# A change to a kernel

A Trainium2 kernel in raw Bass. Each change is traced through the code before it is run; then its result is given, and at the end why.

## The inputs

From the reference program:

~~~python
kernel_name = 'mk_early_fusion_d1_tok_img768_r4_8e5db4'
~~~

The reference program's inputs, by name, type and shape:

~~~text
x: float32 [2, 3, 64, 64]
txt: float32 [2, 32, 192]
L0_tok_W0: float32 [64, 48]
L0_tok_b0: float32 [64]
L0_tok_W1: float32 [64, 192]
L0_tok_b1: float32 [64]
L0_tok_W2: float32 [64, 768]
L0_tok_b2: float32 [64]
L0_tok_Wf: float32 [192, 192]
L0_tok_bf: float32 [192]
L0_tok_idx0: int32 [4096]
L0_tok_idx1: int32 [1024]
L0_tok_idx2: int32 [256]
L0_attn_qkv_w: float32 [192, 576]
L0_attn_qkv_b: float32 [576]
L0_attn_proj_w: float32 [192, 192]
L0_attn_proj_b: float32 [192]
L0_attn_fc1_w: float32 [192, 768]
L0_attn_fc1_b: float32 [768]
L0_attn_fc2_w: float32 [768, 192]
L0_attn_fc2_b: float32 [192]
L0_attn_ln1_w: float32 [192]
L0_attn_ln1_b: float32 [192]
L0_attn_ln2_w: float32 [192]
L0_attn_ln2_b: float32 [192]
L0_ffn_gate_w: float32 [32, 192]
L0_ffn_W1: float32 [32, 192, 512]
L0_ffn_b1: float32 [32, 512]
L0_ffn_W2: float32 [32, 512, 512]
L0_ffn_b2: float32 [32, 512]
L0_ffn_W3: float32 [32, 512, 64]
L0_ffn_b3: float32 [32, 64]
L0_ffn_Wl: float32 [32, 64, 192]
L0_ffn_bl: float32 [32, 192]
~~~

## The kernel

This version passes the check below. Parts that the changes do not touch are left out, as marked.

~~~python
from contextlib import ExitStack
import concourse.bass as bass
from concourse import mybir
ALU = mybir.AluOpType
ACT = mybir.ActivationFunctionType
AX_X = mybir.AxisListType.X
F32 = mybir.dt.float32
BF16 = mybir.dt.bfloat16
I32 = mybir.dt.int32
U32 = mybir.dt.uint32
NBATCH, CH, IMG = 2, 3, 64
TXT = 32
EMB = 64
D = 192
NIMG = IMG * IMG // 16
NTOK = NIMG + TXT
HEAD = 16
HID = 768
E = 32
EHID, BOT = 512, 64
LEVELS = ((1, 5, 6), (2, 3, 24), (4, 1, 96))
TC = 96
NC = NBATCH * NTOK // TC
CPB = NTOK // TC
NT = NBATCH * NTOK
DH = D // 2
SLOTS = 128
MAXB = 2 * NT // SLOTS + E
SHARED = 11520
WBUF = 4
NUMBER, ACTIVE, SPENT, EXPERT, SLOT = range(5)
NQ = 42
GROUPS = [(4 * g, min(4, NQ - 4 * g)) for g in range(11)]
PAIRS = [(2 * i, 0 if i < 16 else 1 if i < 20 else 2) for i in range(21)]
def dram_views(a):
    x = a["x"]
    v = {}
    v["x0"] = x.rearrange("b c y (h w) -> (y h) (b c) w", h=2)
    v["x1"] = x.rearrange("b c (p i) (h w) -> h p (b c) i w", i=2, h=4)
    v["x2"] = x.rearrange("b c (p i) (h w) -> h p (b c) i w", i=4, h=8)
    v["i0"] = a["L0_tok_idx0"].rearrange("(t p g) -> p t g", t=2, p=128)
    v["i1"] = a["L0_tok_idx1"].rearrange("(p k) -> p k", k=8)
    v["i2"] = a["L0_tok_idx2"].rearrange("(p k) -> p k", k=2)
    return v
def column(ap):
    return ap.rearrange("(n o) -> n o", o=1)
def row(ap):
    return ap.rearrange("(o n) -> o n", o=1)
def fusion_kernel(nc, a, out):
    rows = nc.dram_tensor("expert_rows", [(MAXB + 3) * SLOTS, D], F32, kind="Internal").ap()
    dv = dram_views(a)
    out_chunks = out.rearrange("b (c p) d -> (b c) p d", p=TC)
    with ExitStack() as ctx:
        def sb(name, shape, dt=F32):
            return ctx.enter_context(nc.sbuf_tensor(name, shape, dt))
        def sem(name):
            return ctx.enter_context(nc.semaphore(name))
# ... lines 58 to 60 left out
            def carve(name, shape):
                n = 1
                for k in shape[1:]:
                    n *= k
                at[0] += n
                assert at[0] <= SHARED, name
                v = shared[0:shape[0], at[0] - n:at[0]]
                if len(shape) == 3:
                    return v.rearrange("p (a b) -> p a b", b=shape[2])
                return v.rearrange("p (a b c) -> p a b c", b=shape[2], c=shape[3]) if len(shape) == 4 else v
# ... lines 71 to 73 left out
        bank = [ctx.enter_context(nc.psum_tensor(f"bank{i}", [128, 512], F32)) for i in range(8)]
# ... lines 75 to 79 left out
        minus_half = sb("minus_half", [128, NC])
        hat1 = early("hat1", [128, NBATCH, NIMG]); hat2 = sb("hat2", [32, NBATCH, NIMG])
        hat_t = early("hat_t", [128, NBATCH, NIMG])
        off1 = sb("off1", [128, NBATCH]); off2 = sb("off2", [32, NBATCH])
        x0 = early("x0", [128, 6, 32]); x1 = early("x1", [128, 6, 2, 16]); x2 = early("x2", [128, 6, 4, 8])
        x1r = early("x1r", [128, 24, 8]); x2r = early("x2r", [128, 96, 2])
        idx = sb("idx", [128, NQ], I32); hi_i = sb("hi_i", [128, NQ], I32); lo_i = sb("lo_i", [128, NQ], I32)
        hi_bf = sb("hi_bf", [128, NQ], BF16); lo_f = sb("lo_f", [128, NQ])
# ... lines 88 to 97 left out
        tb = sb("tb", [EMB, 3]); bf_bc = sb("bf_bc", [TC, D])
        f0T = early("f0T", [48, 512]); f12T = early("f12T", [96, 4, 128])
        y0T = early("y0T", [EMB, 512]); y1T = sb("y1T", [EMB, 128]); y2T = sb("y2T", [EMB, 32])
        g1 = sb("g1", [128, D]); g2 = sb("g2", [32, D])
        h3 = late("h3", [TC, NC, D]); x2t = late("x2t", [TC, NC, D]); xT = late("xT", [DH + 1, 2, NT])
        h1T = late("h1T", [128, 6, NT])
        h = sb("h", [TC, NC, D]); an = sb("an", [TC, NC, D]); norm = sb("norm", [TC, NC, D])
        stats = sb("stats", [TC, NC, 6]); mv = sb("mv", [TC, NC, 2])
        var_e = sb("var_e", [TC, NC]); r1 = sb("r1", [TC, NC]); r2 = sb("r2", [TC, NC]); r12 = sb("r12", [TC, NC])
        rt = sb("rt", [TC, NC])
        qT = attn("qT", [DH, 2, NT]); oT = attn("oT", [DH + 1, 2, NT])
        qe = attn("qe", [DH, 2, NTOK]); ke = attn("ke", [TC, 2, D])
        kt = attn("kt", [TC, NC, D]); vt = attn("vt", [TC, NC, 2, DH + 1])
        kv = attn("kv", [DH, 4, DH]); ks = attn("ks", [DH, 4, DH]); ksum = sb("ksum", [DH, 4])
        den = attn("den", [DH, 2, NTOK])
        qkv_w = sb("qkv_w", [DH + 1, 2, 3 * D]); proj_w = sb("proj_w", [DH + 1, 2, D])
        fc1_w = sb("fc1_w", [DH, 2, HID]); fc2_w = sb("fc2_w", [128, 6, D])
        fc1_b = sb("fc1_b", [128, 6]); fc2_bc = sb("fc2_bc", [TC, D])
        lnw = sb("lnw", [DH, 4, 2])
        sc = routing("sc", [TC, NC, E]); sm = sb("sm", [TC, NC]); top = sb("top", [TC, NC, 8])
        topi = sb("topi", [TC, NC, 8], U32); topf = sb("topf", [TC, NC, 2]); tw = sb("tw", [TC, NC, 2])
        tws = sb("tws", [TC, NC]); oneh = routing("oneh", [TC, 2, NC, E]); sel = routing("sel", [TC, NC, E])
        cnt = routing("cnt", [TC, NC, E]); pre = routing("pre", [TC, NC + 1, E]); rank = routing("rank", [TC, NC, E])
        place = routing("place", [TC, NC, E]); placed = routing("placed", [TC, NC, E])
        dest_f = sb("dest_f", [TC, NC, 2]); dest = sb("dest", [TC, NC, 2], I32)
        blk_i = sb("blk_i", [TC, E], I32); blk = sb("blk", [TC, 2, E])
        cum = sb("cum", [TC, 2, 2, E]); before = sb("before", [TC, 2, E]); due = sb("due", [TC, E])
        part = sb("part", [128, 1]); facts = sb("facts", [TC, 4, E]); fact = sb("fact", [TC, 4])
        table = sb("table", [1, 5, TC], I32); total = sb("total", [1, 2], I32); total_f = sb("total_f", [1, 2])
        ew1 = sb("ew1", [DH + 1, WBUF, 2, EHID]); ew2 = sb("ew2", [128, WBUF, 4, EHID]); ew3 = sb("ew3", [128, WBUF, 4 * BOT])
        ewl = sb("ewl", [BOT + 1, WBUF, D]); eb2 = sb("eb2", [128, WBUF, EHID])
        zero = sb("zero", [SLOTS, D])
        bx = sb("bx", [SLOTS, D]); bxT = sb("bxT", [DH + 1, 2, SLOTS]); bh1 = sb("bh1", [SLOTS, EHID]); bh1T = sb("bh1T", [128, 4, SLOTS])
        bpre = sb("bpre", [SLOTS, EHID]); bh2 = sb("bh2", [SLOTS, EHID]); bh2T = sb("bh2T", [128, 4, SLOTS])
        bw3 = sb("bw3", [128, 4 * BOT]); bzT = sb("bzT", [BOT + 1, SLOTS]); by = sb("by", [SLOTS, D])
        base = an
        picked_y = h1T[0:TC, :, 0:2 * D].rearrange("p c (k d) -> p c k d", k=2)
        s_x = sem("x_loaded"); s_x12 = sem("x12_loaded"); s_idx = sem("idx_loaded")
        s_tw = sem("token_weights_loaded"); s_aw = sem("attn_weights_loaded"); s_txt = sem("text_loaded")
        s_id = sem("identity_built"); s_cst = sem("constants_built"); s_off = sem("hat_offsets_built")
        s_wT = sem("weights_turned"); s_wTc = sem("turned_weights_copied")
        s_hi = sem("hi_ready"); s_bc = sem("hi_spread"); s_hot = sem("hi_onehot_ready"); s_gat = sem("pair_gathered")
        s_pick = sem("pair_picked"); s_xr = sem("x_reordered"); s_hatp = sem("hat_position"); s_hat = sem("hats_built")
        s_fT = sem("features_turned"); s_fTc = sem("features_copied"); s_y = sem("levels_done"); s_yc = sem("levels_copied")
        s_g = sem("level_fused"); s_gc = sem("level_fused_copied"); s_h = sem("h_summed"); s_hc = sem("h_ready")
        s_st = sem("stats_ready"); s_r = sem("rstd_ready"); s_n = sem("normed"); s_nT = sem("normed_turned")
        s_xT = sem("xT_ready"); s_q = sem("q_done"); s_qe = sem("q_exp"); s_qc = sem("q_ready")
        s_kv = sem("kv_done"); s_ke = sem("k_exp"); s_vc = sem("v_ready"); s_kc = sem("k_ready")
        s_kvs = sem("kv_summed"); s_kvc = sem("kv_ready"); s_o = sem("attn_out"); s_oc = sem("attn_out_ready")
        s_pr = sem("proj_done"); s_x2 = sem("x2_ready"); s_base = sem("base_ready")
        s_f1 = sem("fc1_done"); s_f1c = sem("fc1_ready"); s_f2 = sem("fc2_done"); s_h3 = sem("h3_ready")
        s_lg = sem("logits_done"); s_mx = sem("logits_shifted"); s_ex = sem("exp_done"); s_sel = sem("selected")
        s_rk = sem("ranks_done"); s_sched = sem("schedule_ready"); s_bzo = sem("ones_row_set")
        s_dest = sem("row_numbers_ready"); s_fact = sem("facts_ready"); s_tab = sem("tables_spread")
        s_sc = sem("tokens_scattered"); s_xl = sem("block_loaded"); s_xt = sem("block_turned"); s_xc = sem("block_x_ready")
        s_kl = sem("expert_loaded"); s_w1 = sem("block_w1_done"); s_h1 = [sem(f"block_h1_half_{g}") for g in range(2)]
        s_t1 = sem("block_h1_turned"); s_h1T = [sem(f"block_h1T_half_{g}") for g in range(2)]
# ... lines 155 to 161 left out
        s_dc = sem("vector_chain"); s_pc = sem("pool_chain"); s_ac = sem("scalar_chain"); s_ones = sem("ones_rows")
        block = ctx.enter_context(nc.Block())
        def lookup(eng, t, at, lo, hi):
            return eng.value_load(table[0:1, t, bass.ds(at, 1)], min_val=lo, max_val=hi)
        def blocks(eng):
            return eng.value_load(total[0:1, 0:1], min_val=2, max_val=MAXB)
        def chained(eng, s):
            count = [0]
            def link(ins):
                count[0] += 1
                ins.then_inc(s, 1)
                eng.wait_ge(s, count[0])
            return link
        def load_expert(sp, k, s):
            e = lookup(sp, ACTIVE, k, 0, E - 1)
            def at(name):
                return a[name][bass.ds(e, 1)]
            sp.dma_start(ew1[0:DH, s, :, :], at("L0_ffn_W1").rearrange("o (k p) h -> p (o k) h", p=DH)).then_inc(s_ew[s], 16)
            sp.dma_start(ew1[DH:DH + 1, s, 1, :], at("L0_ffn_b1")).then_inc(s_ew[s], 16)
            sp.dma_start(ew2[:, s, :, :], at("L0_ffn_W2").rearrange("o (k p) h -> p (o k) h", p=128)).then_inc(s_ew[s], 16)
            sp.dma_start(eb2[:, s, :], at("L0_ffn_b2").to_broadcast([128, EHID])).then_inc(s_ew[s], 16)
            sp.dma_start(ew3[:, s, :].rearrange("p (k h) -> p k h", k=4),
                         at("L0_ffn_W3").rearrange("o (k p) h -> p (o k) h", p=128)).then_inc(s_ew[s], 16)
            sp.dma_start(ewl[0:BOT, s, :], at("L0_ffn_Wl").rearrange("o p h -> (o p) h")).then_inc(s_ew[s], 16)
            sp.dma_start(ewl[BOT:BOT + 1, s, :], at("L0_ffn_bl")).then_inc(s_ew[s], 16)
        @block.sync
        def _(sp):
            sp.dma_start(idx[:, 0:32].rearrange("p (t g) -> p t g", t=2), dv["i0"]).then_inc(s_idx, 16)
            sp.dma_start(idx[:, 32:40], dv["i1"]).then_inc(s_idx, 16)
            sp.dma_start(idx[:, 40:42], dv["i2"]).then_inc(s_idx, 16)
            sp.dma_start(x0[:, :, :], dv["x0"]).then_inc(s_x, 16)
            for i in range(4):
                for bc in range(6):
                    sp.dma_start(x1[i:128:4, bc, :, :], dv["x1"][i, :, bc]).then_inc(s_x12, 16)
            for i in range(8):
                for bc in range(6):
                    sp.dma_start(x2[i:128:8, bc, :, :], dv["x2"][i, :, bc]).then_inc(s_x12, 16)
            sp.wait_ge(s_zero, 1)
            sp.dma_start(rows.rearrange("(k p) d -> p k d", p=SLOTS),
                         zero[:, :].unsqueeze(1).to_broadcast([SLOTS, MAXB + 3, D])).then_inc(s_zd, 16)
            sp.wait_ge(s_sched, 1)
            rounds = sp.value_load(total[0:1, 1:2], min_val=1, max_val=E // WBUF)
            def tell_loaded(s, loads):
                sp.wait_ge(s_ew[s], loads)
                sp.nop(nofuse=True).then_inc(s_kl, 1)
            with sp.Fori(0, rounds) as i:
                for j in range(WBUF):
                    k = sp.snap(i * WBUF + j)
                    sp.wait_ge(s_wl, lookup(sp, SPENT, k, 1, MAXB + 1))
                    sp.nop(nofuse=True)
                    load_expert(sp, k, (j + 1) % WBUF)
                    if j:
                        tell_loaded(j, i * 112 + 112)
                tell_loaded(0, i * 112 + 112)
            for c in range(NC):
                sp.wait_ge(s_fin, c + 1)
                sp.dma_start(out_chunks[c], an[:, c, :]).then_inc(s_out, 16)
            sp.wait_ge(s_out, 16 * NC)
        @block.gpsimd
        def _(pool):
            link = chained(pool, s_pc)
            link(pool.memset(ident[:, :], 0.0))
            link(pool.affine_select(out=ident[:, :], in_=ident[:, :], compare_op=ALU.not_equal, fill=1.0, base=0,
                                    pattern=[[-1, 128]], channel_multiplier=1))
            pool.tensor_copy(ident_bf[:, :], ident[:, :]).then_inc(s_id, 1)
            pool.iota(neg_part[:, :], [[0, 1]], base=0, channel_multiplier=-1,
                      allow_small_or_imprecise_dtypes=True).then_inc(s_id, 1)
            pool.iota(iota_slot[:, :], [[1, E]], base=0, channel_multiplier=0,
                      allow_small_or_imprecise_dtypes=True).then_inc(s_id, 1)
            pool.iota(hat_t[:, :, :], [[0, NBATCH], [1, NIMG]], base=0, channel_multiplier=0,
                      allow_small_or_imprecise_dtypes=True).then_inc(s_off, 1)
            pool.iota(off1[:, :], [[64, NBATCH]], base=0, channel_multiplier=-1,
                      allow_small_or_imprecise_dtypes=True).then_inc(s_off, 1)
            pool.iota(off2[:, :], [[16, NBATCH]], base=0, channel_multiplier=-1,
                      allow_small_or_imprecise_dtypes=True).then_inc(s_off, 1)
            pool.memset(ones[:, :], 1.0).then_inc(s_cst, 1)
# ... lines 238 to 252 left out
            for i in range(3):
                pool.dma_start(tb[:, i:i + 1], column(a[f"L0_tok_b{i}"])).then_inc(s_tw, 16)
            pool.dma_start(bf_bc[:, :], row(a["L0_tok_bf"]).to_broadcast([TC, D])).then_inc(s_tw, 16)
            for b in range(NBATCH):
                pool.dma_start(h[TC - TXT:TC, CPB * b + CPB - 1, :], a["txt"][b]).then_inc(s_txt, 16)
            pool.dma_start(qkv_w[0:DH, :, :], a["L0_attn_qkv_w"].rearrange("(k p) n -> p k n", p=DH)).then_inc(s_aw, 16)
# ... lines 259 to 266 left out
            for k in range(6):
                pool.dma_start(fc1_b[:, k:k + 1], column(a["L0_attn_fc1_b"][k * 128:(k + 1) * 128])).then_inc(s_aw, 16)
            pool.dma_start(fc2_bc[:, :], row(a["L0_attn_fc2_b"]).to_broadcast([TC, D])).then_inc(s_aw, 16)
            pool.wait_ge(s_st, 1)
            link(pool.tensor_scalar(var_e[:, :], mv[:, :, 1], 1e-5, None, ALU.add))
            link(pool.tensor_tensor(r1[:, :], var_e[:, :], minus_half[0:TC, :], ALU.pow))
            link(pool.tensor_tensor(rt[:, :], r1[:, :], r1[:, :], ALU.mult))
            link(pool.tensor_tensor(rt[:, :], rt[:, :], mv[:, :, 1], ALU.mult))
            link(pool.tensor_scalar(rt[:, :], rt[:, :], 1e-8, None, ALU.add))
            link(pool.tensor_tensor(r2[:, :], rt[:, :], minus_half[0:TC, :], ALU.pow))
            pool.tensor_tensor(r12[:, :], r1[:, :], r2[:, :], ALU.mult).then_inc(s_r, 1)
            pool.wait_ge(s_r, 1)
            for t in (oT, xT):
# ... lines 280 to 283 left out
            pool.wait_ge(s_st, 2)
            link(pool.tensor_scalar(var_e[:, :], mv[:, :, 1], 1e-8, None, ALU.add))
            pool.tensor_tensor(r1[:, :], var_e[:, :], minus_half[0:TC, :], ALU.pow).then_inc(s_r, 1)
            pool.wait_ge(s_aw, 16 * 21)
            for c in range(NC):
                link(pool.tensor_tensor(base[:, c, :], h[:, c, :], x2t[:, c, :], ALU.add))
                pool.tensor_tensor(base[:, c, :], base[:, c, :], fc2_bc[:, :], ALU.add).then_inc(s_base, 1)
            pool.wait_ge(s_st, 3)
            link(pool.tensor_scalar(var_e[:, :], mv[:, :, 1], 1e-5, None, ALU.add))
            pool.tensor_tensor(r1[:, :], var_e[:, :], minus_half[0:TC, :], ALU.pow).then_inc(s_r, 1)
            pool.wait_ge(s_dest, 1)
            pool.wait_ge(s_zd, 16)
            for c in range(NC):
                for k in range(2):
                    pool.indirect_dma_start(out=rows[:, :], out_offset=bass.IndirectOffsetOnAxis(ap=dest[:, c, k:k + 1], axis=0),
                                            in_=norm[:, c, :], in_offset=None).then_inc(s_sc, 16)
            pool.wait_ge(s_sc, 16 * 2 * NC)
            def load_block(b1):
                pool.dma_start(bx[:, :], rows[bass.ds(b1 * SLOTS, SLOTS), :]).then_inc(s_xl, 16)
            def store_block(b1):
                pool.wait_ge(s_by, b1 + 1)
                pool.nop(nofuse=True)
                pool.dma_start(rows[bass.ds(b1 * SLOTS, SLOTS), :], by[:, :]).then_inc(s_ys, 16)
                pool.wait_ge(s_ys, b1 * 16)
                pool.nop(nofuse=True).then_inc(s_yfree, 1)
            pool.nop(nofuse=True).then_inc(s_yfree, 1)
            nb = blocks(pool)
            load_block(1)
            for b1 in (1, 2):
                pool.wait_ge(s_xt, b1)
                load_block(b1 + 1)
            with pool.Fori(1, nb) as b1:
                pool.wait_ge(s_xt, b1 + 2)
                pool.nop(nofuse=True)
                load_block(b1 + 3)
                store_block(b1)
            store_block(nb)
            for c in range(NC):
                for k in range(2):
                    pool.indirect_dma_start(out=picked_y[:, c, k, :], out_offset=None, in_=rows[:, :],
                                            in_offset=bass.IndirectOffsetOnAxis(ap=dest[:, c, k:k + 1], axis=0)
                                            ).then_inc(s_pk, 16)
        @block.vector
        def _(dve):
            link = chained(dve, s_dc)
            dve.memset(zero[:, :], 0.0).then_inc(s_zero, 1)
            dve.wait_ge(s_idx, 48)
            for (at, n), bits in zip(((0, 32), (32, 8), (40, 2)), (5, 3, 1)):
                dve.tensor_scalar(hi_i[:, at:at + n], idx[:, at:at + n], bits, None, ALU.logical_shift_right)
                last = dve.tensor_scalar(lo_i[:, at:at + n], idx[:, at:at + n], (1 << bits) - 1, None, ALU.bitwise_and)
            link(last)
            dve.tensor_copy(hi_bf[:, :], hi_i[:, :]).then_inc(s_hi, 1)
            link(dve.tensor_copy(lo_f[:, :], lo_i[:, :]))
            dve.wait_ge(s_id, 3)
            for l, (at, n) in enumerate(((0, 32), (32, 8), (40, 2))):
                w = 1 << LEVELS[l][1]
                last = dve.tensor_tensor(lo_mask[l][:, :, :], iota_lo[:, 0:w].unsqueeze(1).to_broadcast([128, n, w]),
                                         lo_f[:, at:at + n].unsqueeze(2).to_broadcast([128, n, w]), ALU.is_equal)
            link(last)
            dve.tensor_scalar(part[:, :], neg_part[:, :], -1.0, None, ALU.mult)
            dve.wait_ge(s_off, 3)
            for l, (t, n) in enumerate(((hat1, 64), (hat2, 16))):
                p = t.shape[0]
                link(dve.tensor_scalar(t[:, :, :], hat_t[0:p, :, :], n / NIMG, 0.5 * n / NIMG - 0.5, ALU.mult, ALU.add))
                dve.tensor_scalar(t[:, :, :], t[:, :, :], 0.0, float(n - 1), ALU.max, ALU.min).then_inc(s_hatp, 1)
            for i, (q, l) in enumerate(PAIRS):
                f, w = LEVELS[l][2], 1 << LEVELS[l][1]
# ... lines 351 to 353 left out
                link(dve.tensor_tensor(tmp, bank[6 + i % 2][:, 0:384].rearrange("p (k f w) -> p k f w", k=2, w=w),
                                       lo_mask[l][:, q0:q0 + 2, :].unsqueeze(2).to_broadcast([128, 2, f, w]), ALU.mult))
                dst = feat[l][:, :, :].rearrange("p b (k f) -> p k b f", f=f // 2)[:, q0:q0 + 2]
                src = picked[:, i % 2, :].rearrange("p (k b f w) -> p k b f w", k=2, b=2, w=w)
                dve.tensor_reduce(dst, src, AX_X, ALU.add).then_inc(s_pick, 1)
            dve.wait_ge(s_fT, 2)
            dve.tensor_copy(f12T[:, :, :], bank[1][0:96, :].rearrange("p (a q) -> p a q", a=4)).then_inc(s_fTc, 1)
# ... lines 361 to 375 left out
            def normalise(dst, src, scale, c):
                return dve.tensor_scalar(dst[:, c, :], src[:, c, :], mv[:, c, 0:1], scale[:, c:c + 1],
                                         ALU.subtract, ALU.mult)
            def turned(first, k_lnw):
                for k in range(2):
                    for b in range(NBATCH):
                        i = 2 * k + b
                        dve.wait_ge(s_nT, first + i + 1)
                        dst = xT[0:DH, k, b * NTOK:(b + 1) * NTOK]
                        if k_lnw is None:
                            ins = dve.tensor_copy(dst, bank[i][0:DH, 0:NTOK])
                        else:
                            ins = dve.tensor_scalar(dst, bank[i][0:DH, 0:NTOK], lnw[:, k_lnw, k:k + 1],
                                                    lnw[:, k_lnw + 1, k:k + 1], ALU.mult, ALU.add)
                        ins.then_inc(s_xT, 1)
            dve.wait_ge(s_r, 1)
# ... lines 392 to 411 left out
            kvp = bank[2][0:DH, 0:4 * (DH + 1)].rearrange("p (g n) -> p g n", g=4)
            dve.tensor_tensor(kv[:, :, :], kvp[:, :, 0:DH], heads[:, :].unsqueeze(1).to_broadcast([DH, 4, DH]), ALU.mult).then_inc(s_kvc, 1)
            link(dve.tensor_copy(ksum[:, :], kvp[:, :, DH]))
            dve.tensor_tensor(ks[:, :, :], heads[:, :].unsqueeze(1).to_broadcast([DH, 4, DH]),
                              ksum[:, :].unsqueeze(2).to_broadcast([DH, 4, DH]), ALU.mult).then_inc(s_kvc, 1)
            for i in range(4):
                b, m = i // 2, i % 2
                dve.wait_ge(s_o, i + 1)
                link(dve.reciprocal(den[:, i % 2, :], bank[6 + i % 2][0:DH, 0:NTOK]))
                dve.tensor_tensor(oT[0:DH, m, b * NTOK:(b + 1) * NTOK], bank[4 + i % 2][0:DH, 0:NTOK], den[:, i % 2, :],
                                  ALU.mult).then_inc(s_oc, 1)
            for c in range(NC):
                dve.wait_ge(s_pr, c + 1)
# ... lines 425 to 448 left out
            lg = bank[4][0:TC, 0:NC * E].rearrange("p (c e) -> p c e", c=NC)
            link(dve.tensor_reduce(sm[:, :], lg, AX_X, ALU.max))
            dve.tensor_tensor(sc[:, :, :], lg, sm[:, :].unsqueeze(2).to_broadcast([TC, NC, E]), ALU.subtract).then_inc(s_mx, 1)
            dve.wait_ge(s_ex, 1)
            link(dve.tensor_reduce(sm[:, :], sc[:, :, :], AX_X, ALU.add))
            link(dve.reciprocal(sm[:, :], sm[:, :]))
            link(dve.tensor_tensor(sc[:, :, :], sc[:, :, :], sm[:, :].unsqueeze(2).to_broadcast([TC, NC, E]), ALU.mult))
            for c in range(NC):
                last = dve.max(top[:, c, :], sc[:, c, :])
# ... lines 458 to 462 left out
            for k in range(2):
                last = dve.tensor_tensor(oneh[:, k, :, :], iota_slot[0:TC, 0:E].unsqueeze(1).to_broadcast([TC, NC, E]),
                                         topf[:, :, k:k + 1].to_broadcast([TC, NC, E]), ALU.is_equal)
            link(last)
            ins = dve.tensor_tensor(sel[:, :, :], oneh[:, 0, :, :], oneh[:, 1, :, :], ALU.add)
            ins.then_inc(s_sel, 1)
            link(dve.tensor_tensor(tws[:, :], top[:, :, 0], top[:, :, 1], ALU.add))
            link(dve.tensor_scalar(tws[:, :], tws[:, :], 1e-20, None, ALU.add))
            link(dve.reciprocal(tws[:, :], tws[:, :]))
            link(dve.tensor_tensor(tw[:, :, :], top[:, :, 0:2], tws[:, :].unsqueeze(2).to_broadcast([TC, NC, 2]), ALU.mult))
            dve.wait_ge(s_rk, 1)
            link(dve.tensor_copy(cnt[:, :, :], bank[5][0:TC, 0:NC * E].rearrange("p (c e) -> p c e", c=NC)))
            link(dve.memset(pre[:, 0, :], 0.0))
            for c in range(NC):
                link(dve.tensor_tensor(pre[:, c + 1, :], pre[:, c, :], cnt[:, c, :], ALU.add))
            link(dve.tensor_tensor(rank[:, :, :], bank[5][0:TC, NC * E:2 * NC * E].rearrange("p (c e) -> p c e", c=NC),
                                   pre[:, 0:NC, :], ALU.add))
            link(dve.tensor_scalar(due[:, :], pre[:, NC, :], float(SLOTS - 1), None, ALU.add))
            link(dve.tensor_copy(blk_i[:, :], due[:, :]))
            link(dve.tensor_scalar(blk_i[:, :], blk_i[:, :], SLOTS.bit_length() - 1, None, ALU.logical_shift_right))
            dve.tensor_scalar(blk[:, 1, :], pre[:, NC, :], 0.0, None, ALU.is_gt)
            link(dve.tensor_copy(blk[:, 0, :], blk_i[:, :]))
            link(dve.tensor_copy(cum[:, 0, :, :], blk[:, :, :]))
            at, step = 0, 1
            while step < E:
                dve.tensor_copy(cum[:, 1 - at, :, 0:step], cum[:, at, :, 0:step])
                link(dve.tensor_tensor(cum[:, 1 - at, :, step:E], cum[:, at, :, step:E], cum[:, at, :, 0:E - step], ALU.add))
                at, step = 1 - at, 2 * step
            upto = cum[:, at, :, :]
            link(dve.tensor_tensor(before[:, :, :], upto, blk[:, :, :], ALU.subtract))
            link(dve.tensor_scalar(due[:, :], before[:, 1, :], float(WBUF), None, ALU.add))
            for t, (limit, count) in enumerate(((before[:, 0, :], blk[:, 1, :]), (upto[:, 1, :], ones[0:TC, 0:E]),
                                                (due[:, :], blk[:, 0, :]), (before[:, 0, :], ones[0:TC, 0:E]))):
                last = dve.scalar_tensor_tensor(out=facts[:, t, :], in0=limit, scalar=part[0:TC, 0:1], in1=count,
                                                op0=ALU.is_le, op1=ALU.mult)
            link(last)
            link(dve.tensor_reduce(fact[:, :], facts[:, :, :], AX_X, ALU.add))
            dve.tensor_scalar(fact[:, ACTIVE:ACTIVE + 1], fact[:, ACTIVE:ACTIVE + 1], float(E - 1), None, ALU.min)
            link(dve.tensor_scalar(fact[:, SPENT:SPENT + 1], fact[:, SPENT:SPENT + 1], 1.0, None, ALU.add))
            dve.nop(nofuse=True).then_inc(s_fact, 1)
            link(dve.tensor_copy(total_f[0:1, :], upto[0:1, :, E - 1]))
            link(dve.tensor_copy(total[0:1, :], total_f[0:1, :]))
            link(dve.tensor_scalar(total_f[0:1, 1:2], total_f[0:1, 1:2], float(WBUF - 1), None, ALU.add))
            link(dve.tensor_copy(total[0:1, 1:2], total_f[0:1, 1:2]))
            link(dve.tensor_scalar(total[0:1, 1:2], total[0:1, 1:2], WBUF.bit_length() - 1, None, ALU.logical_shift_right))
            dve.wait_ge(s_tab, 1)
            link(dve.tensor_copy(table[0:1, 0:4, :], bank[6][0:1, 0:4 * TC].rearrange("p (t n) -> p t n", t=4)))
            link(dve.tensor_scalar(table[0:1, SLOT, :], table[0:1, NUMBER, :], WBUF - 1, None, ALU.bitwise_and))
            dve.nop(nofuse=True).then_inc(s_sched, 1)
            link(dve.tensor_scalar(before[:, 0, :], before[:, 0, :], 1.0, float(SLOTS), ALU.add, ALU.mult))
            link(dve.tensor_tensor(place[:, :, :], rank[:, :, :], before[:, 0, :].unsqueeze(1).to_broadcast([TC, NC, E]), ALU.add))
            for k in range(2):
                link(dve.tensor_tensor(placed[:, :, :], place[:, :, :], oneh[:, k, :, :], ALU.mult))
                link(dve.tensor_reduce(dest_f[:, :, k], placed[:, :, :], AX_X, ALU.add))
            link(dve.tensor_copy(dest[:, :, :], dest_f[:, :, :]))
            dve.nop(nofuse=True).then_inc(s_dest, 1)
            def copy_turned(dst, src, done):
                for g in range(2):
                    dve.tensor_copy(dst[:, 2 * g:2 * g + 2, :],
                                    src[:, g * 2 * SLOTS:(g + 1) * 2 * SLOTS].rearrange("p (k s) -> p k s", k=2)).then_inc(done[g], 1)
            def copy_h1(b1):
                dve.wait_ge(s_t1, b1)
                dve.nop(nofuse=True)
                copy_turned(bh1T, bank[2], s_h1T)
            def second_layers(b1, at):
                dve.wait_ge(s_w2, b1)
                slot = lookup(dve, SLOT, at, 0, WBUF - 1)
                dve.nop(nofuse=True)
                for g in range(2):
                    f = slice(g * EHID // 2, (g + 1) * EHID // 2)
                    dve.tensor_tensor(bpre[:, f], bank[1][:, f], eb2[:, bass.ds(slot, 1), f].rearrange("p o f -> p (o f)"),
                                      ALU.add).then_inc(s_pre[g], 1)
                dve.wait_ge(s_t2, b1)
                dve.nop(nofuse=True)
                copy_turned(bh2T, bank[3], s_h2T)
                e1 = lookup(dve, EXPERT, at, 1, E)
                dve.wait_ge(s_w3, b1)
                dve.nop(nofuse=True)
                dve.tensor_scalar(bzT[0:BOT, :], bank[5][0:BOT, 0:SLOTS], b3T[:, bass.ds(e1, 1)], None, ALU.add).then_inc(s_z, 1)
            nb = blocks(dve)
            copy_h1(1)
            with dve.Fori(0, nb - 1) as b:
                b1 = dve.snap(b + 1)
                second_layers(b1, b)
                copy_h1(b1 + 1)
            second_layers(nb, nb - 1)
            dve.wait_ge(s_pk, 16 * 2 * NC)
            for c in range(NC):
                link(dve.scalar_tensor_tensor(out=norm[:, c, :], in0=picked_y[:, c, 0, :], scalar=tw[:, c, 0:1],
                                              in1=h3[:, c, :], op0=ALU.mult, op1=ALU.add))
                dve.scalar_tensor_tensor(out=an[:, c, :], in0=picked_y[:, c, 1, :], scalar=tw[:, c, 1:2],
                                         in1=norm[:, c, :], op0=ALU.mult, op1=ALU.add).then_inc(s_fin, 1)
        @block.scalar
        def _(act):
            link = chained(act, s_ac)
            act.wait_ge(s_x12, 16 * 72)
            for b in range(NBATCH):
                for iy in range(2):
                    o = b * 12 + iy * 6
                    act.copy(x1r[:, o:o + 6, :].rearrange("p (x c) l -> p c x l", c=3),
                             x1[:, 3 * b:3 * b + 3, iy, :].rearrange("p c (l x) -> p c x l", x=2)).then_inc(s_xr, 1)
                for iy in range(4):
                    o = b * 48 + iy * 12
                    act.copy(x2r[:, o:o + 12, :].rearrange("p (x c) l -> p c x l", c=3),
                             x2[:, 3 * b:3 * b + 3, iy, :].rearrange("p c (l x) -> p c x l", x=4)).then_inc(s_xr, 1)
            act.wait_ge(s_id, 3)
            for g, (q, n) in enumerate(GROUPS):
                act.wait_ge(s_bc, g + 1)
                if g >= 2:
                    act.wait_ge(s_gat, 2 * (g - 1))
                link(act.activation(hot_t[:, g % 2, 0:n * 128], bank[4 + g % 2][:, 0:n * 128], ACT.Abs, bias=neg_part[:, 0:1]))
                act.activation(hot[:, g % 2, 0:n * 128], hot_t[:, g % 2, 0:n * 128], ACT.Relu, scale=-1.0, bias=1.0).then_inc(s_hot, 1)
            act.wait_ge(s_hatp, 2)
            for t, o in ((hat1, off1), (hat2, off2)):
                for b in range(NBATCH):
                    link(act.activation(t[:, b, :], t[:, b, :], ACT.Abs, bias=o[:, b:b + 1]))
            for t in (hat1, hat2):
                act.activation(t[:, :, :], t[:, :, :], ACT.Relu, scale=-1.0, bias=1.0).then_inc(s_hat, 1)
            act.wait_ge(s_wT, 1)
            act.copy(w2T[:, :, :], bank[0][0:96, :].rearrange("p (g e) -> p g e", g=8)).then_inc(s_wTc, 1)
            act.wait_ge(s_wT, 2)
            act.copy(w0T[:, :], bank[1][0:48, 0:64]).then_inc(s_wTc, 1)
            act.copy(w1T[:, :, :], bank[1][0:96, 64:192].rearrange("p (g e) -> p g e", g=2)).then_inc(s_wTc, 1)
            act.copy(wfT[:, 2, :], bank[1][0:EMB, 192:384]).then_inc(s_wTc, 1)
            act.wait_ge(s_wT, 3)
            act.copy(wfT[:, 0:2, :], bank[2][0:EMB, 0:384].rearrange("p (l d) -> p l d", l=2)).then_inc(s_wTc, 1)
            act.wait_ge(s_wT, 4)
            act.copy(gateT[:, :, :], bank[3][0:DH, 0:64].rearrange("p (k e) -> p k e", k=2)).then_inc(s_wTc, 1)
            act.copy(b3T[:, 1:E + 1], bank[3][0:BOT, 320:352]).then_inc(s_wTc, 1)
            act.wait_ge(s_fT, 1)
            act.copy(f0T[:, :], bank[0][0:48, :]).then_inc(s_fTc, 1)
            act.wait_ge(s_y, 1)
            act.wait_ge(s_tw, 16 * 10)
            act.activation(y0T[:, :], bank[2][0:EMB, :], ACT.Identity, bias=tb[:, 0:1]).then_inc(s_yc, 1)
            act.wait_ge(s_g, 1)
            act.copy(g1[:, :], bank[4][:, 0:D]).then_inc(s_gc, 1)
            act.wait_ge(s_g, 2)
            act.copy(g2[:, :], bank[5][0:32, 0:D]).then_inc(s_gc, 1)
            for i in range(4):
                act.wait_ge(s_q, i + 1)
# ... lines 603 to 605 left out
            for c in range(NC):
# ... lines 607 to 609 left out
                act.activation(ke[:, c % 2, :], bank[c % 2][0:TC, 0:D], ACT.Exp).then_inc(s_vc, 1)
                act.copy(vt[:, c, :, 0:DH], bank[c % 2][0:TC, D:2 * D].rearrange("p (m e) -> p m e", m=2)).then_inc(s_ke, 1)
            for i in range(12):
                f, b = i // 2, i % 2
# ... lines 614 to 617 left out
            act.activation(sc[:, :, :], sc[:, :, :], ACT.Exp).then_inc(s_ex, 1)
            act.wait_ge(s_sched, 1)
            def copy_x(b1):
                act.wait_ge(s_xt, b1)
                act.nop(nofuse=True)
                act.copy(bxT[0:DH, :, :], bank[4][0:DH, 0:2 * SLOTS].rearrange("p (k s) -> p k s", k=2)).then_inc(s_xc, 1)
            def gelu_1(b1):
                act.wait_ge(s_w1, b1)
                act.nop(nofuse=True)
                for g in range(2):
                    f = slice(g * EHID // 2, (g + 1) * EHID // 2)
                    act.activation(bh1[:, f], bank[0][:, f], ACT.Gelu).then_inc(s_h1[g], 1)
            def gelu_2(b1):
                for g in range(2):
                    f = slice(g * EHID // 2, (g + 1) * EHID // 2)
                    act.wait_ge(s_pre[g], b1)
                    act.nop(nofuse=True)
                    act.activation(bh2[:, f], bpre[:, f], ACT.Gelu).then_inc(s_h2[g], 1)
            def fetch_w3(at):
                slot = lookup(act, SLOT, at, 0, WBUF - 1)
                act.copy(bw3[:, :], ew3[:, bass.ds(slot, 1), :].rearrange("p o f -> p (o f)")).then_inc(s_w3c, 1)
            def copy_y(b1):
                act.wait_ge(s_wl, b1 + 1)
                act.nop(nofuse=True)
                act.wait_ge(s_yfree, b1)
                act.nop(nofuse=True)
                act.copy(by[:, :], bank[6][0:SLOTS, 0:D]).then_inc(s_by, 1)
            act.nop(nofuse=True).then_inc(s_by, 1)
            nb = blocks(act)
# ... lines 647 to 659 left out
        def _(pe):
            pe.wait_ge(s_hi, 1)
            pe.wait_ge(s_id, 3)
            def spread(g):
                q, n = GROUPS[g]
                if g >= 2:
                    pe.wait_ge(s_hot, g - 1)
                for k in range(n):
                    ins = pe.matmul(bank[4 + g % 2][:, k * 128:(k + 1) * 128], hi_bf[:, q + k:q + k + 1].to_broadcast([128, 128]),
                                    ident_bf[:, :], start=True, stop=True)
                ins.then_inc(s_bc, 1)
            def gather(g):
# ... lines 672 to 675 left out
                if g == 8:
                    pe.wait_ge(s_xr, 12)
                for k in range(0, n, 2):
                    i = (q + k) // 2
                    l = PAIRS[i][1]
                    rows = (x0, x1r, x2r)[l][:, :, :].rearrange("p f w -> p (f w)")
                    if i >= 2:
                        pe.wait_ge(s_pick, i - 1)
# ... lines 684 to 713 left out
            pe.wait_ge(s_pick, 16)
            for b in range(NBATCH):
                for t in range(2):
                    ins = pe.transpose(bank[0][0:48, (b * 2 + t) * 128:(b * 2 + t + 1) * 128],
                                       feat[0][:, b, t * 48:(t + 1) * 48], ident[:, :])
            ins.then_inc(s_fT, 1)
            pe.wait_ge(s_pick, 21)
            for b in range(NBATCH):
                pe.transpose(bank[1][0:96, b * 128:(b + 1) * 128], feat[1][:, b, :], ident[:, :])
            for b in range(NBATCH):
                ins = pe.transpose(bank[1][0:96, 256 + b * 128:256 + (b + 1) * 128], feat[2][:, b, :], ident[:, :])
            ins.then_inc(s_fT, 1)
# ... lines 726 to 748 left out
            def turn_normed(first):
                pe.wait_ge(s_n, first + NC)
                for k in range(2):
                    for b in range(NBATCH):
                        for t in range(CPB):
                            ins = pe.transpose(bank[2 * k + b][0:DH, t * TC:(t + 1) * TC],
                                               norm[:, b * CPB + t, k * DH:(k + 1) * DH], ident[0:TC, 0:TC])
                        ins.then_inc(s_nT, 1)
# ... lines 757 to 776 left out
            pe.wait_ge(s_kc, NC)
            for b in range(NBATCH):
                for m in range(2):
                    for t in range(CPB):
# ... lines 781 to 834 left out
            ins.then_inc(s_tab, 1)
            pe.wait_ge(s_sched, 1)
            def turn_block(b1):
                pe.wait_ge(s_xl, b1 * 16)
                pe.nop(nofuse=True)
                for k in range(2):
                    ins = pe.transpose(bank[4][0:DH, k * SLOTS:(k + 1) * SLOTS], bx[:, k * DH:(k + 1) * DH], ident[:, :])
                ins.then_inc(s_xt, 1)
            def w1_block(b1, at):
                pe.wait_ge(s_xc, b1)
                pe.nop(nofuse=True)
                slot = lookup(pe, SLOT, at, 0, WBUF - 1)
                pe.wait_ge(s_kl, lookup(pe, NUMBER, at, 1, E))
                pe.nop(nofuse=True)
                for k in range(2):
                    r = DH + k
                    ins = pe.matmul(bank[0][:, :], bxT[0:r, k, :], ew1[0:r, bass.ds(slot, 1), k, :].rearrange("p o f -> p (o f)"),
                                    start=(k == 0), stop=(k == 1))
                ins.then_inc(s_w1, 1)
            def turn_hidden(b1, hidden, ready, to, done):
                for k in range(4):
                    if k % 2 == 0:
                        pe.wait_ge(ready[k // 2], b1)
                        pe.nop(nofuse=True)
                    ins = pe.transpose(to[:, k * SLOTS:(k + 1) * SLOTS], hidden[:, k * 128:(k + 1) * 128], ident[:, :])
                ins.then_inc(done, 1)
            def w2_block(b1, at):
                slot = lookup(pe, SLOT, at, 0, WBUF - 1)
                for k in range(4):
                    if k % 2 == 0:
                        pe.wait_ge(s_h1T[k // 2], b1)
                        pe.nop(nofuse=True)
                    ins = pe.matmul(bank[1][:, :], bh1T[:, k, :], ew2[:, bass.ds(slot, 1), k, :].rearrange("p o f -> p (o f)"),
                                    start=(k == 0), stop=(k == 3))
                ins.then_inc(s_w2, 1)
                return slot
            def w3_block(b1):
                pe.wait_ge(s_w3c, b1)
                pe.nop(nofuse=True)
                for k in range(4):
                    if k % 2 == 0:
                        pe.wait_ge(s_h2T[k // 2], b1)
                        pe.nop(nofuse=True)
                    ins = pe.matmul(bank[5][0:BOT, 0:SLOTS], bw3[:, k * BOT:(k + 1) * BOT], bh2T[:, k, :], start=(k == 0), stop=(k == 3))
                ins.then_inc(s_w3, 1)
            def wl_block(b1, slot):
                pe.wait_ge(s_z, b1)
                pe.nop(nofuse=True)
                pe.wait_ge(s_by, b1)
                pe.nop(nofuse=True)
                pe.matmul(bank[6][:, 0:D], bzT[:, :], ewl[:, bass.ds(slot, 1), :].rearrange("p o f -> p (o f)"),
                          start=True, stop=True).then_inc(s_wl, 1)
# ... lines 887 to 904 left out
_INS = (["x", "txt"] + [f"L0_tok_{n}" for n in ("W0", "b0", "W1", "b1", "W2", "b2", "Wf", "bf", "idx0", "idx1", "idx2")]
# ... lines 906 to 908 left out
def kernel(**inputs):
# ... lines 910 to 915 left out
    for name in _INS:
        a = _np.ascontiguousarray(inputs[name])
        arrays[f"in_{name}_dram"] = a
        args[name] = nc.dram_tensor(f"in_{name}_dram", a.shape, _mybir.dt.from_np(a.dtype), kind="ExternalInput").ap()
    out = nc.dram_tensor("out_0_dram", (NBATCH, NTOK, D), F32, kind="ExternalOutput").ap()
# ... lines 921 to 924 left out
~~~

## The check

Each version is built for the chip and then run in the instruction-level simulator with its race detector on. The run must end, and the outputs must be finite and agree with the reference within bounds. A version can fail by a data race, a semaphore race, a deadlock, NaN or inf, wrong values, a read of memory that it has not written, or a refusal by the build. The simulator fills memory that was never written with NaN and refuses most reads of bytes that still belong to an earlier tile.

## Change 1, to the kernel above

~~~diff
--- before.py
+++ after.py
@@ -121,7 +121,7 @@
         place = routing("place", [TC, NC, E]); placed = routing("placed", [TC, NC, E])
         dest_f = sb("dest_f", [TC, NC, 2]); dest = sb("dest", [TC, NC, 2], I32)
         blk_i = sb("blk_i", [TC, E], I32); blk = sb("blk", [TC, 2, E])
-        cum = sb("cum", [TC, 2, 2, E]); before = sb("before", [TC, 2, E]); due = sb("due", [TC, E])
+        cum = sb("cum", [TC, 2, 2, E]); before = sb("before", [TC, 2, E]); due = sb("due", [TC, E]); row_0 = sb("row_0", [TC, E])
         part = sb("part", [128, 1]); facts = sb("facts", [TC, 4, E]); fact = sb("fact", [TC, 4])
         table = sb("table", [1, 5, TC], I32); total = sb("total", [1, 2], I32); total_f = sb("total_f", [1, 2])
         ew1 = sb("ew1", [DH + 1, WBUF, 2, EHID]); ew2 = sb("ew2", [128, WBUF, 4, EHID]); ew3 = sb("ew3", [128, WBUF, 4 * BOT])
@@ -191,11 +191,11 @@
             sp.dma_start(idx[:, 40:42], dv["i2"]).then_inc(s_idx, 16)
             sp.dma_start(x0[:, :, :], dv["x0"]).then_inc(s_x, 16)
             for i in range(4):
-                for bc in range(6):
-                    sp.dma_start(x1[i:128:4, bc, :, :], dv["x1"][i, :, bc]).then_inc(s_x12, 16)
+                for iy in range(2):
+                    sp.dma_start(x1[i:128:4, :, iy, :], dv["x1"][i, :, :, iy]).then_inc(s_x12, 16)
             for i in range(8):
-                for bc in range(6):
-                    sp.dma_start(x2[i:128:8, bc, :, :], dv["x2"][i, :, bc]).then_inc(s_x12, 16)
+                for iy in range(4):
+                    sp.dma_start(x2[i:128:8, :, iy, :], dv["x2"][i, :, :, iy]).then_inc(s_x12, 16)
             sp.wait_ge(s_zero, 1)
             sp.dma_start(rows.rearrange("(k p) d -> p k d", p=SLOTS),
                          zero[:, :].unsqueeze(1).to_broadcast([SLOTS, MAXB + 3, D])).then_inc(s_zd, 16)
@@ -206,6 +206,8 @@
                 sp.nop(nofuse=True).then_inc(s_kl, 1)
             with sp.Fori(0, rounds) as i:
                 for j in range(WBUF):
+                    if j:
+                        sp.wait_ge(s_xl, 16)
                     k = sp.snap(i * WBUF + j)
                     sp.wait_ge(s_wl, lookup(sp, SPENT, k, 1, MAXB + 1))
                     sp.nop(nofuse=True)
@@ -490,6 +492,13 @@
                 at, step = 1 - at, 2 * step
             upto = cum[:, at, :, :]
             link(dve.tensor_tensor(before[:, :, :], upto, blk[:, :, :], ALU.subtract))
+            link(dve.tensor_scalar(row_0[:, :], before[:, 0, :], 1.0, float(SLOTS), ALU.add, ALU.mult))
+            link(dve.tensor_tensor(place[:, :, :], rank[:, :, :], row_0[:, :].unsqueeze(1).to_broadcast([TC, NC, E]), ALU.add))
+            for k in range(2):
+                link(dve.tensor_tensor(placed[:, :, :], place[:, :, :], oneh[:, k, :, :], ALU.mult))
+                link(dve.tensor_reduce(dest_f[:, :, k], placed[:, :, :], AX_X, ALU.add))
+            link(dve.tensor_copy(dest[:, :, :], dest_f[:, :, :]))
+            dve.nop(nofuse=True).then_inc(s_dest, 1)
             link(dve.tensor_scalar(due[:, :], before[:, 1, :], float(WBUF), None, ALU.add))
             for t, (limit, count) in enumerate(((before[:, 0, :], blk[:, 1, :]), (upto[:, 1, :], ones[0:TC, 0:E]),
                                                 (due[:, :], blk[:, 0, :]), (before[:, 0, :], ones[0:TC, 0:E]))):
@@ -509,13 +518,6 @@
             link(dve.tensor_copy(table[0:1, 0:4, :], bank[6][0:1, 0:4 * TC].rearrange("p (t n) -> p t n", t=4)))
             link(dve.tensor_scalar(table[0:1, SLOT, :], table[0:1, NUMBER, :], WBUF - 1, None, ALU.bitwise_and))
             dve.nop(nofuse=True).then_inc(s_sched, 1)
-            link(dve.tensor_scalar(before[:, 0, :], before[:, 0, :], 1.0, float(SLOTS), ALU.add, ALU.mult))
-            link(dve.tensor_tensor(place[:, :, :], rank[:, :, :], before[:, 0, :].unsqueeze(1).to_broadcast([TC, NC, E]), ALU.add))
-            for k in range(2):
-                link(dve.tensor_tensor(placed[:, :, :], place[:, :, :], oneh[:, k, :, :], ALU.mult))
-                link(dve.tensor_reduce(dest_f[:, :, k], placed[:, :, :], AX_X, ALU.add))
-            link(dve.tensor_copy(dest[:, :, :], dest_f[:, :, :]))
-            dve.nop(nofuse=True).then_inc(s_dest, 1)
             def copy_turned(dst, src, done):
                 for g in range(2):
                     dve.tensor_copy(dst[:, 2 * g:2 * g + 2, :],
@@ -555,18 +557,21 @@
         @block.scalar
         def _(act):
             link = chained(act, s_ac)
-            act.wait_ge(s_x12, 16 * 72)
-            for b in range(NBATCH):
-                for iy in range(2):
-                    o = b * 12 + iy * 6
-                    act.copy(x1r[:, o:o + 6, :].rearrange("p (x c) l -> p c x l", c=3),
-                             x1[:, 3 * b:3 * b + 3, iy, :].rearrange("p c (l x) -> p c x l", x=2)).then_inc(s_xr, 1)
-                for iy in range(4):
-                    o = b * 48 + iy * 12
-                    act.copy(x2r[:, o:o + 12, :].rearrange("p (x c) l -> p c x l", c=3),
-                             x2[:, 3 * b:3 * b + 3, iy, :].rearrange("p c (l x) -> p c x l", x=4)).then_inc(s_xr, 1)
+            def reorder_x():
+                act.wait_ge(s_x12, 16 * 40)
+                for b in range(NBATCH):
+                    for iy in range(2):
+                        o = b * 12 + iy * 6
+                        act.copy(x1r[:, o:o + 6, :].rearrange("p (x c) l -> p c x l", c=3),
+                                 x1[:, 3 * b:3 * b + 3, iy, :].rearrange("p c (l x) -> p c x l", x=2)).then_inc(s_xr, 1)
+                    for iy in range(4):
+                        o = b * 48 + iy * 12
+                        act.copy(x2r[:, o:o + 12, :].rearrange("p (x c) l -> p c x l", c=3),
+                                 x2[:, 3 * b:3 * b + 3, iy, :].rearrange("p c (l x) -> p c x l", x=4)).then_inc(s_xr, 1)
             act.wait_ge(s_id, 3)
             for g, (q, n) in enumerate(GROUPS):
+                if g == 7:
+                    reorder_x()
                 act.wait_ge(s_bc, g + 1)
                 if g >= 2:
                     act.wait_ge(s_gat, 2 * (g - 1))
~~~

### Trace

1. Hunks in order.
 - Buffers: adds `row_0`, `[TC, E]` F32, 128 bytes per partition.
 - Sync queue, loads: `x1` and `x2` are loaded per `iy` instead of per `bc`, on `s_x12`.
 - Sync queue, expert loop: adds `sp.wait_ge(s_xl, 16)` for j of 1, 2 and 3.
 - Vector, added block: the computation of `place`, `placed`, `dest_f` and `dest`, and the increment of `s_dest`, move above the facts. The scaled row base goes to `row_0` instead of back into `before[:, 0, :]`.
 - Vector, removed block: the same work leaves its place after `s_sched`.
 - Scalar: the twelve reorder copies become `reorder_x()`, called at g == 7, with the wait changed from `16 * 72` to `16 * 40`.

2. Are shapes and coverage of the image loads right? With IMG 64, `x1` has p = 32, i = 2, h = 4, w = 16. `dv["x1"][i, :, :, iy]` is [32, 6, 16], and `x1[i:128:4, :, iy, :]` is also [32, 6, 16]. `x2` has p = 16, i = 4, h = 8, w = 8, so both sides are [16, 6, 8]. Partitions come from dim 0 alone, stepping 4 or 8 rows; the innermost runs are contiguous. The (b c) merge is uniform: b steps 3·4096 and c steps 4096. All `iy` values are covered, so each byte of both tiles is written once.

3. Does the new count match? 4·2 = 8 and 8·4 = 32, together 40 DMAs. The wait `16 * 40` = 640 is the full total. It can pass only when every DMA has posted all its increments, so partial completions cannot satisfy it early.

4. Does moving the reorder to g == 7 close a cycle? `reorder_x()` waits only on sync-queue DMAs, which are issued without waiting for another engine. Twelve copies give `s_xr` = 2·(2+4) = 12, and the tensor queue waits `pe.wait_ge(s_xr, 12)` at gather g == 8. Groups 0 to 7 cover q 0 to 31, which `PAIRS` maps to level 0 and `x0`; level 1 begins at q = 32, group 8. So `x1r` and `x2r` are first read after that wait. At g = 7 the scalar engine has released `s_hot` 7, and the tensor engine can finish spreads and gathers up to there without `s_xr` on the printed lines. Part of gather is left out. The groups 8 to 10 continue after the copies, which wait on nothing in that loop.

5. Does the wait on `s_xl` deadlock? At i = 0, j = 0 the sync queue loads expert 0 into slot 1. At j = 1 it waits for `load_block(1)`. The Pool queue reaches that load after `s_dest`, `s_zd` and `s_sc` = 16·12 = 192. `s_zd` comes from a DMA issued by the sync queue before its `s_sched` wait, `s_dest` comes from the vector queue, and `s_sc` from Pool's own scatters. None needs expert 1. In later trips the value is already at least 16. Can another increment meet the wait? `load_block(2)` follows `wait_ge(s_xt, 1)`, and `turn_block(1)` itself waits for `s_xl` 16, so the first load alone supplies the 16. The wait closes.

6. Is the moved arithmetic complete? `rank`, `oneh` and `before` are all written by the vector engine and followed by `link` waits before the new block. `row_0` is written under its own name by a linked `tensor_scalar`, then read by the `place` addition. Each `placed` is linked before its reduction, and the reduction is linked before the next k overwrites `placed`. The last `tensor_copy` to `dest` is linked before the `nop`, so that increment does not rely on a sequencer instruction as a completion signal. `before[:, 0, :]` now keeps its unscaled values for the facts, as they require. The destination row numbers are unchanged: (before + 1)·128 plus rank, summed through the one-hot.

7. Which guarantees travelled with `s_dest`? The old order on the vector queue was: write `total`, write `table`, `s_sched`, compute `dest`, `s_dest`. A waiter on `s_dest` therefore also had `total` complete. Now `s_dest` rises before these lines:
 `link(dve.tensor_copy(total[0:1, :], total_f[0:1, :]))`
 and the additions and shift on `total[0:1, 1:2]`, and before `s_sched`.
 The question is who reads `total` or `table` behind `s_dest` only.

8. Readers by engine. Sync has `sp.wait_ge(s_sched, 1)` before its loads of `total` and `table`. Tensor and scalar each print a `wait_ge(s_sched, 1)`. The vector queue has its own linked chain. Pool prints:
 `pool.wait_ge(s_dest, 1)`, `pool.wait_ge(s_zd, 16)`, twelve scatters, `pool.wait_ge(s_sc, 16 * 2 * NC)`, one `nop` that raises `s_yfree`, then `nb = blocks(pool)`.
 `blocks` is `value_load(total[0:1, 0:1], ...)`. No wait on `s_sched` stands in this printed stretch.

9. Could another wait order it? `s_sc` is raised by Pool's own DMAs. `s_zd` follows `s_zero` and the sync queue's zero DMA, both issued long before `total`. `s_dest` is now raised ahead of the write. The first Pool wait that would imply `s_sched` is `pool.wait_ge(s_xt, b1)`, through the tensor queue, but `blocks(pool)` precedes it. The vector write waits for nothing from Pool. So the write of `total[0:1, 0:1]` and Pool's read have no ordering path in either direction. The new `s_xl` wait on the sync queue adds no edge to Pool either.

10. Does timing hide it? Twelve scatters, each with a fixed completion cost of about two microseconds by the Trainium skill's DMA page, may well outlast the short vector chain, so the read probably gets the right count. That is duration, not a semaphore. A detector that judges by ordering flags the pair even when the read comes after the write, because the missing edge does not depend on values.

11. Remaining places. The early scatters read `norm` and `dest`. The later rewrite of `norm` follows `s_pk`, after Pool's full `s_sc` wait, and nothing printed rewrites `dest`. `row_0` adds 128 bytes per partition; the space total cannot be formed from the printed lines, and this growth is small.

12. Weighing: the input loads, reorder and sync wait appear sound. The moved `s_dest` strips Pool's `value_load` of `total` from its only ordering with the vector engine's write. The forecast is a report of a data race on `total`, ahead of any less certain reading of unwritten bytes or a wrong block count.

Verdict before the run: it fails with a data race (chance of passing: 4 in 100).

### Result

The version failed with a data race.

~~~text
RaceCondition: Single-core race (core 0)
READ(total) without proper synchronization with prior op WRITE(total) which is DVE instruction #251, but this READ is only synchronized with DVE instructions through #241.
Prior Instruction I-1124 : DVE TensorCopy wait:S[vector_chain]>=122 out=[dt.int32@total_set:[[2, 1], [1, 2]]] in=[dt.float32@total_f_set:[[2, 1], [1, 2]]]  update:S[vector_chain]++1
Current Instruction I-546 :  PL TensorLoad out=[R[Pool_tmp_load_total_545]] in=[dt.int32@total_set:[[2, 1], [1, 1]]] 
~~~

## Trying a fix

Steps 7 to 9 found this fault: Pool's TensorLoad I-546 is `blocks(pool)`, synchronized through DVE #241, while the `total` write I-1124 is DVE #251. The repair must order that load behind `s_sched`; `s_dest` can stay early. Other printed readers of `total` or `table` are covered.

~~~diff
--- before.py
+++ after.py
@@ -310,4 +310,5 @@
                 pool.nop(nofuse=True).then_inc(s_yfree, 1)
             pool.nop(nofuse=True).then_inc(s_yfree, 1)
+            pool.wait_ge(s_sched, 1)
             nb = blocks(pool)
             load_block(1)
~~~

`s_sched` rises once, after the linked writes of `total` and `table`, so Pool's load gets its missing edge and the scatters still start from `s_dest`. The vector queue reaches `s_sched` through `s_tab`, which needs nothing from Pool's blocks on the printed lines, so no cycle is expected. No buffer is added by the repair. The remaining risk is a second fault hidden by the first, in the early scatters or the `s_xl` wait. Chance of passing: 92 in 100.

The patched version passed the check.

The run confirms that a wait on `s_sched` before `blocks(pool)` gives the missing order, in the simulator only, since the patched version was not run on a chip. The patch cures the fault and leaves the early scatters in place. It gives up a possible overlap: `load_block(1)` uses neither `nb` nor `total`, so moving that call above the new wait would also do; that order was not run.

## Why change 1 failed

The deciding rule, from the architecture page of the Trainium skill, is that engines run independently and order only through semaphores. In the first kernel `s_dest` rose after `s_sched`, on the same queue, and that alone protected Pool's load of `total`. A chip would be exposed too: the scatters may usually hide the race, but a late write could give Pool a wrong block count.

The trace in hindsight. The forecast was right, and steps 7 to 9 decided it.

Step 9 has one false phrase: "The vector write waits for nothing from Pool". The vector queue had earlier waited on Pool's `s_id`, `s_off` and `s_r`. None of these lies at or after Pool's load, so the finding stands. Its "both issued long before `total`" is only a guess for the sync queue's zero DMA, which no printed wait orders before that write. Step 5's experts 0 and 1 are places in the list of active experts: `load_expert` looks the expert's number up in `table`. Step 7 is loose where it names additions on `total[0:1, 1:2]`: there is one addition, on `total_f[0:1, 1:2]`, and its result is then copied to `total[0:1, 1:2]` and shifted there.

The counts recompute correctly: 8 + 32 = 40 DMAs give 640, twelve copies, and 16·12 = 192. Step 4 rested partly on the left-out gather, and step 10's timing was a guess. The pass of the patched version settles the doubts about deadlock, space and the image loads for the build and the simulated run only.

To carry over. When a semaphore increment is moved earlier on its queue, list everything its waiters read or write afterwards, not only the data it is named for. Each access that now follows the increment and conflicts with one of theirs needs another ordering path, which may be a direct wait or may run through other engines.
